# A change to a kernel

A Trainium2 kernel in raw Bass. Each change is traced through the code before it is run; then its result is given, and at the end why.

## The inputs

From the reference program:

~~~python
kernel_name = 'mk_pixart_resid_d1_seqx_r4_a1d9ce'
~~~

The reference program's inputs, by name, type and shape:

~~~text
x: float32 [8, 256, 256]
ctx_1024: float32 [8, 77, 256]
condB_pt: float32 [8]
_lenS2: int32 [8]
L0_xcond_W_a: float32 [256, 256]
L0_xcond_W_c: float32 [256, 512]
L0_ffn_rW1: float32 [128, 256]
L0_ffn_rb1: float32 [128]
L0_ffn_ln_g: float32 [128]
L0_ffn_ln_b: float32 [128]
L0_ffn_rW2: float32 [8, 128]
L0_ffn_rb2: float32 [8]
L0_ffn_qW: float32 [8, 256, 256]
L0_ffn_qb: float32 [8, 256]
L0_ffn_kW: float32 [8, 256, 256]
L0_ffn_kb: float32 [8, 256]
L0_ffn_vW: float32 [8, 256, 256]
L0_ffn_vb: float32 [8, 256]
L0_ffn_oW: float32 [8, 256, 256]
L0_ffn_ob: float32 [8, 256]
~~~

## The kernel

This version passes the check below. Parts that the changes do not touch are left out, as marked.

~~~python
from contextlib import ExitStack
import concourse.bass as bass
from concourse import mybir
ALU = mybir.AluOpType
ACT = mybir.ActivationFunctionType
AX = mybir.AxisListType
F32 = mybir.dt.float32
BF16 = mybir.dt.bfloat16
I32 = mybir.dt.int32
class Step:
    def __init__(self, eng, sem):
        self.eng, self.sem, self.done = eng, sem, 0
    def begin(self, turn, per):
        self.turn, self.per, self.local = turn, per, 0
    def __call__(self, ins, apart=None):
        self.local += 1
        ins.then_inc(self.sem, 1)
        self.eng.wait_ge(self.sem, self.turn * self.per + (self.done + self.local))
        if apart:
            apart(self.eng)
    def end(self, turns):
        assert self.local == self.per, self.local
        self.done += turns * self.per
def pixart_block(nc, x, ctx_e, ctx_t, p_t, src_len, waT, wcT, rw1T, rb1, ln_g, ln_b, rw2T, rb2,
                 qwT, kwT, qkb, vwT, vb, owT, ob, out):
    B, S, E = x.shape
    L = ctx_e.shape[1]
    NE = qwT.shape[0]
    R = rw1T.shape[1]
    H = 16
    D = E // H
    P = 128
    TT = S // P
    KT = E // P
    NT = B * TT
    G = 4
    NG = H // G
    V1 = D + 1
    KR = 6 * D
    KM = KR + 2
    SCALE = float(D) ** -0.5
    WINDOW, DEV_POW, NEG, EPS = 16.0, 128.0, 1e9, 1e-5
    assert TT == 2 and KT == 2 and NG == 4 and E == H * D and NE % 2 == 0 and R == P
    NJ = NE // 2
    HP = P // D
    PARTS = (((0, 1), 0), ((0, 1), 2), ((0,), 4), ((2,), 5)), (((0, 1, 2), 0), ((0, 1), 3), ((0,), 5))
    order = [[m for run, _ in PARTS[n] for m in run] for n in range(2)]
    assert sorted(zip(*order)) == [(0, 0), (0, 1), (0, 2), (1, 0), (1, 1), (2, 0)]
    with ExitStack() as st:
        def sb(name, shape, dt=F32):
            return st.enter_context(nc.sbuf_tensor(name, shape, dt))
        def psum(name):
            return st.enter_context(nc.psum_tensor(name, [P, 512], F32))
        def sem(name):
            return st.enter_context(nc.semaphore(name))
# ... lines 56 to 111 left out
        xs = [sb(f"xs{p}", [P, KT, S]) for p in range(2)]
        wqkv = [sb(f"wqkv{p}", [P, 3, KT, E]) for p in range(2)]
        bqk = sb("bqk", [P, 2 * NE, KT])
        bv = [sb(f"bv{p}", [P, E]) for p in range(2)]
        wo = [sb(f"wo{p}", [P, KT, E]) for p in range(2)]
        x32 = [sb(f"x32{n}", [P, KT, S]) for n in range(2)]
        rest = [sb(f"rest{n}", [P, KT, S]) for n in range(2)]
        parts = [sb(f"parts{n}", [P, 3, KT, S], BF16) for n in range(2)]
        packed = [nc.dram_tensor(f"packed{n}", (3, P, KT * S), BF16).ap() for n in range(2)]
        Qp = [sb(f"Qp{p}", [KM, H, S], BF16) for p in range(2)]
        Kp = [sb(f"Kp{p}", [KM, H, S], BF16) for p in range(2)]
        vaug = [sb(f"vaug{p}", [P, TT, H, V1]) for p in range(2)]
        negm = [sb(f"negm{p}", [P, TT, G]) for p in range(2)]
        mhl = [sb(f"mhl{p}", [P, TT, 2 * G], BF16) for p in range(2)]
        mT = [sb(f"mT{p}", [2 * G, S], BF16) for p in range(2)]
        NP_ = 4
        pexp = [sb(f"pexp{n}", [P, TT, S]) for n in range(NP_)]
        oun = sb("oun", [P, NG, S])
        rcp = sb("rcp", [P, TT, H])
        rgt = sb("rgt", [P, TT, H])
        onm = sb("onm", [P, TT, H, D])
        onT = sb("onT", [P, KT, S])
        NS = 3
        S_BANK, BACK = (0, 1, 2, 1), (4, 2, 4, 2)
        psS = [psum(f"psS{n}") for n in range(NS)]
        psT = [psum(f"psT{n}") for n in range(2)]
        psV = psum("psV")
        psM = [psum("psA"), psum("psB")]
        bank_a, bank_b, bank_c, bank_d = (psS[0], psS[1]), (psS[2], psT[0]), (psT[1], psV), (psM[0], psM[1])
        x_in, const_in, bc_in = sem("x_in"), sem("const_in"), sem("bc_in")
        enc_in = [sem(f"enc_in{q}") for q in range(2)]
        w_in = [sem(f"w_in{p}") for p in range(2)]
        wo_in, mrow_in, stored = sem("wo_in"), sem("mrow_in"), sem("stored")
        xs_in = [sem(f"xs_in{p}") for p in range(2)]
        ident_made, iota_made, pool_step = sem("ident_made"), sem("iota_made"), sem("pool_step")
        dve_step = sem("dve_step")
        masks_made, gauss_arg, gauss_made = sem("masks_made"), sem("gauss_arg"), sem("gauss_made")
        waenc_ps, waenc_made = sem("waenc_ps"), sem("waenc_made")
        var_made, rstd_made = sem("var_made"), sem("rstd_made")
        hn_made, hnT_ps, hnT_made = sem("hn_made"), sem("hnT_ps"), sem("hnT_made")
        score_ps, smax_made, sexp_made = sem("score_ps"), sem("smax_made"), sem("sexp_made")
        al_made, alT_ps, alT_made = sem("al_made"), sem("alT_ps"), sem("alT_made")
        cx_ps, cx_made, co_ps, tanh_made = sem("cx_ps"), sem("cx_made"), sem("co_ps"), sem("tanh_made")
        rh_ps, rh_made, rhT_ps, rhT_made, lg_ps = (sem("rh_ps"), sem("rh_made"), sem("rhT_ps"),
                                                   sem("rhT_made"), sem("lg_ps"))
        lsub_made, lexp_made, gt_made, gT_ps, gT_made, ob_ps, ob_added = (
            sem("lsub_made"), sem("lexp_made"), sem("gt_made"), sem("gT_ps"), sem("gT_made"),
            sem("ob_ps"), sem("ob_added"))
        xT_kept = sem("xT_kept")
        s_ps, max_made, t_ps, exp_made = sem("s_ps"), sem("max_made"), sem("t_ps"), sem("exp_made")
        pv_ps, oun_made = sem("pv_ps"), sem("oun_made")
        misc_ps = [sem("miscA_ps"), sem("miscB_ps")]
        misc_free = [sem("miscA_free"), sem("miscB_free")]
        mhi_made, mhl_made = sem("mhi_made"), sem("mhl_made")
        rcp_made, rgt_made = sem("rcp_made"), sem("rgt_made")
        t1_ps, onm_made, t2_ps, onT_made = sem("t1_ps"), sem("onm_made"), sem("t2_ps"), sem("onT_made")
        hi_made, mid_made, rest_made = sem("hi_made"), sem("mid_made"), sem("rest_made")
        split_made = sem("split_made")
        parts_out, slots_in = sem("parts_out"), sem("slots_in")
        EXTRAS = [[[], [("m", 1, 1)], [("t1", 0, 0)], [("t1", 1, 1)]],
                  [[], [("m", 2, 1), ("t2", 0, 0)], [("o", 0, 1)], []],
                  [[("pq", 0, 0)], [("m", 3, 1)], [], [("pk", 0, 0)]],
                  [[], [("m", 0, 1)], [("v", 0, 0)], []]]
        ROW = [e for quarter in EXTRAS for step in quarter for e in step]
        UNITS = NE * B
        def unit_of(what, g, row):
            return row + {"pq": 2, "pk": 2, "v": 1, "t1": -1, "t2": -1, "o": -1}.get(
                what, 1 if (what, g) == ("m", 0) else 0)
        BEFORE = [("pq", 0, 0), ("pk", 0, 0), ("v", 0, 0), ("pq", 0, 1), ("pk", 0, 1), ("m", 0, 0)]
        bank_of = {(w, g): b for w, g, b in ROW}
        per_row = [sum(b == n for _, _, b in ROW) for n in range(2)]
        ordinal, used = {}, [0, 0]
        for w, g, u in BEFORE + [(w, g, unit_of(w, g, row)) for row in range(UNITS + 1) for w, g, _ in ROW]:
            if 0 <= u < UNITS and (w, g, u) not in ordinal:
                ordinal[(w, g, u)] = used[bank_of[(w, g)]]
                used[bank_of[(w, g)]] += 1
        def use(what, g, u):
            b = bank_of[(what, g)]
            if isinstance(u, int):
                return b, ordinal[(what, g, u)]
            some = 4
            return b, u * per_row[b] + (ordinal[(what, g, some)] - some * per_row[b])
        def bank_written(eng, what, g, u):
            b, n = use(what, g, u)
            eng.wait_ge(misc_ps[b], n + 1)
            return psM[b], misc_free[b]
        def open_bank(pe, what, g, u):
            b, n = use(what, g, u)
            if not (isinstance(n, int) and n == 0):
                pe.wait_ge(misc_free[b], n)
            return psM[b], misc_ps[b]
        def emptied(eng, what, g, u):
            b, n = use(what, g, u)
            eng.wait_ge(misc_free[b], n + 1)
        def rows(eng, quarter):
            quarter(0, 0, 0)
            quarter(0, 1, 0)
            def two_rows(u):
                for n in range(2, 10):
                    if not (isinstance(u, int) and u + n // 4 >= UNITS):
                        quarter(u + n // 4, n % 4, n // 4 % 2)
            with eng.Fori(0, UNITS // 2 - 1) as i:
                two_rows(2 * i)
            two_rows(UNITS - 2)
        def there(u):
            return not isinstance(u, int) or 0 <= u < UNITS
        MIDDLE = [(2, 2), (3, 1)]
        SLOTS_IN = 16 * sum(len(runs) for runs in PARTS)
        S_AHEAD = [(2, 0), (3, 0), (0, 1), (1, 1)]
        block = st.enter_context(nc.Block())
        carried = [0]
        def apart(eng):
            carried[0] += 1
            c = carried[0] % 8
            if eng.engine == nc.vector.engine:
                eng.memset(carry[:, c:c + 1], 0.0)
            else:
                eng.tensor_tensor(carry[:, 8 + c:9 + c], mhalf[:, 0:1], mhalf[:, 0:1], ALU.mult)
        @block.sync
        def _(sp):
            sp.dma_start(acc[:], x.rearrange("b (t p) e -> p (b t) e", p=P)).then_inc(x_in, 16)
            sp.dma_start(pt[:], p_t.partition_broadcast(P)).then_inc(bc_in, 16)
            sp.dma_start(len_i[:], src_len.partition_broadcast(P)).then_inc(bc_in, 16)
            for dst, src in ((encT, ctx_t.rearrange("(k p) n -> p k n", p=P)),
                             (wa, waT.rearrange("(k p) n -> p k n", p=P)),
                             (wc, wcT.rearrange("(k p) n -> p k n", p=P)),
                             (rw1, rw1T.rearrange("(k p) n -> p k n", p=P)),
                             (rw2, rw2T), (obr, ob), (bqk, qkb),
                             (rb1_b, rb1.partition_broadcast(P)), (lng_b, ln_g.partition_broadcast(P)),
                             (lnb_b, ln_b.partition_broadcast(P)), (rb2_b, rb2.partition_broadcast(P))):
                sp.dma_start(dst[:], src).then_inc(const_in, 16)
            for q in range(2):
                sp.dma_start(enc[q][:], ctx_e[q]).then_inc(enc_in[q], 16)
            with sp.Fori(1, B // 2) as i:
                for q in range(2):
                    sp.wait_ge(cx_ps, 2 * i + (q - 1))
                    sp.dma_start(enc[q][:], ctx_e[2 * i + q]).then_inc(enc_in[q], 16)
            def load_qkv(p, jo):
                e = 2 * jo + p
                for n, w in enumerate((qwT, kwT, vwT)):
                    sp.dma_start(wqkv[p][:, n], w[e].rearrange("(k p) o -> p k o", p=P)).then_inc(w_in[p], 16)
                sp.dma_start(bv[p][:], vb[e].partition_broadcast(P)).then_inc(w_in[p], 16)
            def load_o(p, jo):
                sp.dma_start(wo[p][:], owT[2 * jo + p].rearrange("(k p) o -> p k o", p=P)).then_inc(wo_in, 16)
            def load_x(p, b):
                sp.dma_start(xs[p][:], xT[:, b]).then_inc(xs_in[p], 16)
            def send_max(p, g, u):
                emptied(sp, "m", g, u)
                n = 4 * u + g
                if not (isinstance(n, int) and n == 0):
                    sp.wait_ge(mrow_in, 16 * n)
                sp.dma_start(Qp[p][KR:KM, G * g:G * g + G, :], mT[g % 2][:]).then_inc(mrow_in, 16)
            def parts_to_dram(n, low, u):
                if low:
                    sp.wait_ge(split_made, 2 * u + n + 1)
                    sp.dma_start(packed[n][1:3].rearrange("m p f -> p m f"),
                                 parts[n][:, 1:3].rearrange("p m k s -> p m (k s)")).then_inc(parts_out, 16)
                else:
                    sp.wait_ge(hi_made, 2 * u + n + 1)
                    sp.dma_start(packed[n][0], parts[n][:, 0].rearrange("p k s -> p (k s)")).then_inc(parts_out, 16)
            def slots_from_dram(n, p, u):
                for run, at in PARTS[n]:
                    sp.dma_start((Qp, Kp)[n][p][D * at:D * at + D * len(run)].rearrange("p h s -> p (h s)"),
                                 packed[n][run[0]:run[0] + len(run)].rearrange("m (r h) f -> (m r) (h f)", r=D)
                                 ).then_inc(slots_in, 16)
            def before_slots(u):
                sp.wait_ge(parts_out, 64 * u + 64)
                if not (isinstance(u, int) and u < 2):
                    sp.wait_ge(t_ps, H * u - H)
            for p in range(2):
                load_qkv(p, 0)
                load_o(p, 0)
            sp.wait_ge(wo_in, 32)
            sp.wait_ge(xT_kept, B)
            load_x(0, 0)
            load_x(1, 0)
            for u in range(2):
                for n in range(2):
                    parts_to_dram(n, False, u)
                for n in range(2):
                    parts_to_dram(n, True, u)
                if u == 0:
                    before_slots(0)
                    for n in (1, 0):
                        slots_from_dram(n, 0, 0)
                    sp.wait_ge(slots_in, SLOTS_IN)
            send_max(0, 0, 0)
            def row(jo, b, p):
                u = 2 * b + (2 * B * jo + p)
                first, last = (isinstance(b, int) and b == n for n in (0, B - 1))
                if first and p == 1 and jo > 0:
                    sp.wait_ge(wo_in, 32 * (jo + 1))
                one_more = not (last and p == 1 and jo + 1 == NJ)
                two_more = not (last and jo + 1 == NJ)
                if one_more:
                    before_slots(u + 1)
                    slots_from_dram(1, 1 - p, u + 1)
                send_max(p, 1, u)
                if one_more:
                    slots_from_dram(0, 1 - p, u + 1)
                if last and jo + 1 < NJ:
                    load_qkv(p, jo + 1)
                if two_more:
                    load_x(p, 0 if last else b + 1)
                send_max(p, 2, u)
                send_max(p, 3, u)
                if two_more:
                    sp.wait_ge(slots_in, SLOTS_IN * u + 2 * SLOTS_IN)
                    for n in range(2):
                        parts_to_dram(n, False, u + 2)
                if one_more:
                    send_max(1 - p, 0, u + 1)
                if two_more:
                    for n in range(2):
                        parts_to_dram(n, True, u + 2)
                if last and p == 1 and jo + 1 < NJ:
                    emptied(sp, "o", 0, u - 1)
                    load_o(0, jo + 1)
                if first and p == 0 and jo > 0:
                    emptied(sp, "o", 0, u - 1)
                    load_o(1, jo)
            for jo in range(NJ):
                for p in range(2):
                    row(jo, 0, p)
                with sp.Fori(1, B - 1) as b:
                    for p in range(2):
                        row(jo, b, p)
                for p in range(2):
                    row(jo, B - 1, p)
            emptied(sp, "o", 0, UNITS - 1)
            sp.dma_start(out.rearrange("b (t p) e -> p (b t) e", p=P), acc[:]).then_inc(stored, 16)
            sp.wait_ge(stored, 16)
            for p in range(2):
                sp.wait_ge(xs_in[p], 8 * UNITS)
            sp.wait_ge(mrow_in, 16 * NG * UNITS)
            sp.wait_ge(parts_out, 64 * UNITS)
            sp.wait_ge(slots_in, SLOTS_IN * UNITS)
        @block.gpsimd
        def _(pool):
            own = Step(pool, pool_step)
            own.begin(0, 3)
            own(pool.memset(ident[:], 0.0))
            own(pool.affine_select(out=ident[:], in_=ident[:], compare_op=ALU.not_equal, fill=1.0, base=0,
                                   pattern=[[-1, P]], channel_multiplier=1))
            pool.tensor_copy(ident_bf[:], ident[:]).then_inc(ident_made, 1)
            pool.iota(idx[:], pattern=[[1, L]], base=0, channel_multiplier=0,
                      allow_small_or_imprecise_dtypes=True).then_inc(iota_made, 1)
            pool.iota(rank[:], pattern=[[-1, NE]], base=NE, channel_multiplier=0,
                      allow_small_or_imprecise_dtypes=True).then_inc(iota_made, 1)
            for p in range(2):
                pool.memset(vaug[p][:, :, :, D:V1], 1.0)
            own(pool.memset(mhalf[:], -0.5))
            own.end(1)
            with pool.Fori(0, B // 2) as i:
                for n in range(3):
                    for q in range(2):
                        pool.wait_ge(var_made, 6 * i + (2 * n + q + 1))
                        pool.tensor_tensor(rstd[q][:], veps[q][:], mhalf[:], ALU.pow).then_inc(rstd_made, 1)
            def unit(u):
                for n in range(2):
                    pool.wait_ge(hi_made, 2 * u + n + 1)
                    pool.tensor_tensor(rest[n][:], x32[n][:], parts[n][:, 0], ALU.subtract).then_inc(rest_made, 1)
                for n in range(2):
                    pool.wait_ge(mid_made, 2 * u + n + 1)
                    pool.tensor_tensor(parts[n][:, 2], rest[n][:], parts[n][:, 1],
                                       ALU.subtract).then_inc(split_made, 1)
            for u in range(2):
                unit(u)
            with pool.Fori(2, UNITS) as u:
                unit(u)
        @block.tensor
        def _(pe):
            pe.wait_ge(ident_made, 1)
            pe.wait_ge(const_in, 16 * 11)
            half = B * L // 2
            for m in range(KT):
                for c in range(2):
                    for k in range(KT):
                        mm = pe.matmul(psS[0][:, 0:half] if (m, c) == (0, 0) else
                                       [psS[1], psS[2], psT[0]][2 * m + c - 1][:, 0:half],
                                       wa[:, k, m * P:m * P + P], encT[:, k, c * half:c * half + half],
                                       start=(k == 0), stop=(k == KT - 1))
                    mm.then_inc(waenc_ps, 1)
            pe.wait_ge(waenc_made, 4)
            def turn(q):
                for k in range(KT):
                    for t in range(TT):
                        mm = pe.transpose(bank_a[q][:, k * S + t * P:k * S + t * P + P],
                                          hn[q][:, t, k * P:k * P + P], ident[:])
                mm.then_inc(hnT_ps, 1)
            with pe.Fori(0, B // 2) as i:
                for q in range(2):
                    pe.wait_ge(hn_made, 4 * i + (q + 1))
# ... lines 405 to 418 left out
                for q in range(2):
                    pe.wait_ge(alT_made, 2 * i + (q + 1))
                    pe.wait_ge(enc_in[q], 16 * i + 16)
                    for k in range(KT):
                        mm = pe.matmul(bank_c[q][:, k * S:k * S + S], enc[q][:, k * P:k * P + P], alT[q][:],
                                       start=True, stop=True)
                    mm.then_inc(cx_ps, 1)
                for q in range(2):
# ... lines 427 to 448 left out
                for q in range(2):
                    pe.wait_ge(rhT_made, 2 * i + (q + 1))
                    for t in range(TT):
                        mm = pe.matmul(bank_c[q][:, t * NE:t * NE + NE], rhT[q][:, t * P:t * P + P], rw2[:],
                                       start=True, stop=True)
                    mm.then_inc(lg_ps, 1)
            pe.wait_ge(gt_made, 1)
# ... lines 456 to 460 left out
            for b in range(B):
                if b > 1:
                    pe.wait_ge(ob_added, b - 1)
                for t in range(TT):
                    mm = pe.matmul(psM[b % 2][:, t * E:t * E + E], gT[:, TT * b + t, :], obr[:],
                                   start=True, stop=True)
                mm.then_inc(ob_ps, 1)
            pe.wait_ge(ob_added, B)
            def project(what, n, p, u):
                ps, written = open_bank(pe, what, 0, u)
                for m in range(2):
                    for k in range(KT):
                        c = slice(m * P, m * P + P)
                        mm = (pe.matmul(ps[:, m * S:m * S + S], wqkv[p][:, n, k, c], xT[:, u % (2 * B) // 2, k, :],
                                        start=(k == 0), stop=(k == KT - 1)) if n < 2 else
                              pe.matmul(ps[:, m * E:m * E + E], xs[p][:, k, c], wqkv[p][:, n, k, :],
                                        start=(k == 0), stop=(k == KT - 1)))
                mm.then_inc(written, 1)
            def turn_max(g, u):
                pe.wait_ge(mhl_made, 4 * u + g + 1)
                ps, written = open_bank(pe, "m", g, u)
                for t in range(TT):
                    mm = pe.transpose(ps[:].bitcast(BF16)[0:2 * G, t * P:t * P + P], mhl[g % 2][:, t, :], ident_bf[:])
                mm.then_inc(written, 1)
            def scores(p, g, j, u):
                h = G * g + j
                if h == 0:
                    pe.wait_ge(slots_in, SLOTS_IN * u + SLOTS_IN)
                n = H * u + h
                if not (isinstance(n, int) and n < BACK[j]):
                    pe.wait_ge(max_made, n - BACK[j] + 1)
                for t in range(TT):
                    mm = pe.matmul(psS[S_BANK[j]][:, t * S:t * S + S], Qp[p][0:KR, h, t * P:t * P + P],
                                   Kp[p][0:KR, h, :], start=True, stop=True)
                mm.then_inc(s_ps, 1)
            def scores_T(p, h, u):
                n = H * u + h
                if not (isinstance(n, int) and n < 2):
                    pe.wait_ge(exp_made, n - 1)
                for k in range(TT):
                    mm = pe.matmul(psT[h % 2][:, k * S:k * S + S], Kp[p][0:KM, h, k * P:k * P + P],
                                   Qp[p][0:KM, h, :], start=True, stop=True)
                mm.then_inc(t_ps, 1)
            def values(p, h, u):
                g, j = h // G, h % G
                if h == 0:
                    emptied(pe, "v", 0, u)
                if j == 0 and not (isinstance(u, int) and NG * u + g == 0):
                    pe.wait_ge(oun_made, NG * u + g)
                pe.wait_ge(exp_made, H * u + h + 1)
                for k in range(TT):
# ... lines 512 to 516 left out
            def by_token(t, u):
                pe.wait_ge(oun_made, NG * u + NG)
                ps, written = open_bank(pe, "t1", t, u)
                for g in range(NG):
                    mm = pe.transpose(ps[:, g * P:g * P + P], oun[:, g, t * P:t * P + P], ident[:])
                mm.then_inc(written, 1)
            def by_width(u):
                for t in range(TT):
                    emptied(pe, "t1", t, u)
                ps, written = open_bank(pe, "t2", 0, u)
                for k in range(KT):
                    for t in range(TT):
                        mm = pe.transpose(ps[:, k * S + t * P:k * S + t * P + P],
                                          onm[:, t, k * H // KT:(k + 1) * H // KT, :].rearrange("p h d -> p (h d)"),
                                          ident[:])
                mm.then_inc(written, 1)
            def output(p, u):
                emptied(pe, "t2", 0, u)
                ps, written = open_bank(pe, "o", 0, u)
                for t in range(TT):
                    for k in range(KT):
                        mm = pe.matmul(ps[:, t * E:t * E + E], onT[:, k, t * P:t * P + P], wo[p][:, k, :],
                                       start=(k == 0), stop=(k == KT - 1))
                mm.then_inc(written, 1)
            def extra(what, g, p, u):
                if what == "m":
                    turn_max(g, u)
                elif what == "t1":
                    by_token(g, u)
                elif what == "t2":
                    by_width(u)
                elif what == "o":
                    output(p, u)
                else:
                    if what == "pq":
                        pe.wait_ge(w_in[p], 64 * (u // (2 * B)) + 64)
                    elif what == "v":
                        pe.wait_ge(xs_in[p], 8 * (u - p) + 16)
                    project(what, {"pq": 0, "pk": 1, "v": 2}[what], p, u)
            extra("pq", 0, 0, 0)
            extra("pk", 0, 0, 0)
            extra("v", 0, 0, 0)
            extra("pq", 0, 1, 1)
            extra("pk", 0, 1, 1)
            for j in range(G):
                scores(0, 0, j, 0)
            turn_max(0, 0)
            for j in range(G):
                scores(0, 1, j, 0)
            def quarter(u, g, p):
                sg, du = S_AHEAD[g]
                pe.wait_ge(mrow_in, 16 * NG * u + 16 * (g + 1))
                for j in range(G):
                    if there(u + du):
                        scores((p + du) % 2, sg, j, u + du)
                    h = G * g + j
                    scores_T(p, h, u)
                    if j != 2:
                        if h >= 2:
                            values(p, h - 2, u)
                        elif there(u - 1):
                            values(1 - p, H + h - 2, u - 1)
                    for what, eg, _ in EXTRAS[g][j]:
                        v = unit_of(what, eg, u)
                        if there(v):
                            extra(what, eg, (p + unit_of(what, eg, 0)) % 2, v)
                    if j == 2:
                        values(p, h - 2, u)
            rows(pe, quarter)
            values(1, H - 2, UNITS - 1)
            values(1, H - 1, UNITS - 1)
            for what, eg in (("t1", 0), ("t1", 1), ("t2", 0), ("o", 0)):
                extra(what, eg, 1, UNITS - 1)
        @block.scalar
        def _(act):
# ... lines 592 to 599 left out
            def flat(a):
                return a[:].rearrange("p k s -> p (k s)")
            with act.Fori(0, B // 2) as i:
                for q in range(2):
                    act.wait_ge(hnT_ps, 4 * i + (q + 1))
# ... lines 605 to 631 left out
            for n in range(4):
                last = act.activation(gT[:, 4 * n:4 * n + 4, :].rearrange("p a b -> p (a b)"),
                                      [psS[0], psS[1], psS[2], psT[0]][n][0:NE, :], ACT.Copy)
            last.then_inc(gT_made, 1)
            def keep_max(g, u):
                ps, free = bank_written(act, "m", g, u)
                act.activation(mT[g % 2][:], ps[:].bitcast(BF16)[0:2 * G, 0:S], ACT.Copy).then_inc(free, 1)
            def middle(n, u):
                act.wait_ge(rest_made, 2 * u + n + 1)
                act.activation(parts[n][:, 1], rest[n][:], ACT.Copy).then_inc(mid_made, 1)
# ... lines 642 to 645 left out
            def undivided(g, u):
                act.wait_ge(pv_ps, NG * u + g + 1)
                act.activation(oun[:, g, :], psV[:, (g % 2) * S:(g % 2) * S + S], ACT.Copy).then_inc(oun_made, 1)
            def keep_on(u):
                ps, free = bank_written(act, "t2", 0, u)
                act.activation(onT[:].rearrange("p k s -> p (k s)"), ps[:], ACT.Copy).then_inc(free, 1)
            def quarter(u, g, p):
                for j in range(G):
                    h = G * g + j
                    act.wait_ge(t_ps, H * u + h + 1)
                    act.activation(pexp[h % NP_][:].rearrange("p k s -> p (k s)"), psT[h % 2][:],
                                   ACT.Exp, scale=SCALE).then_inc(exp_made, 1)
                    if j == 1:
                        if g > 0:
                            undivided(g - 1, u)
                        elif there(u - 1):
                            undivided(NG - 1, u - 1)
                    if there(u + 2) and (g, j) in MIDDLE:
                        middle(MIDDLE.index((g, j)), u + 2)
                    for what, eg, _ in EXTRAS[g][j]:
                        v = unit_of(what, eg, u)
                        if there(v):
                            if what == "m":
                                keep_max(eg, v)
                            elif what == "t2":
                                keep_on(v)
            rows(act, quarter)
            undivided(NG - 1, UNITS - 1)
            keep_on(UNITS - 1)
        @block.vector
        def _(dve):
# ... lines 677 to 683 left out
            own(dve.tensor_scalar(w_start[:], pt[:], -WINDOW, 0.0, ALU.add, ALU.max))
            own(dve.tensor_scalar(w_end[:], pt[:], WINDOW, None, ALU.add))
            own(dve.tensor_copy(len_f[:], len_i[:]))
            own(dve.tensor_tensor(w_end[:], w_end[:], len_f[:], ALU.min))
            idx_b = idx[:].unsqueeze(1).to_broadcast([P, B, L])
            def per_batch(a):
                return a[:].unsqueeze(2).to_broadcast([P, B, L])
# ... lines 691 to 700 left out
            def stats_of(tiles, q):
                for t in range(TT):
                    last = dve.bn_stats(stats[q][:, t, :], tiles[t])
                own(last, apart)
                for t in range(TT):
                    last = dve.bn_aggr(mv[q][:, t, :], stats[q][:, t, :])
                own(last)
                dve.tensor_scalar(veps[q][:], mv[q][:, :, 1], EPS, None, ALU.add).then_inc(var_made, 1)
            def normalise(dst, tiles, n, i, q):
                dve.wait_ge(rstd_made, 6 * i + (2 * n + q + 1))
                for t in range(TT):
                    last = dve.tensor_scalar(dst[:, t, :], tiles[t], mv[q][:, t, 0:1], rstd[q][:, t:t + 1],
                                             ALU.subtract, ALU.mult)
                return last
            with dve.Fori(0, B // 2) as i:
                own.begin(i, 32)
                tiles = [[acc[:, TT * (2 * i + q) + t, :] for t in range(TT)] for q in range(2)]
# ... lines 718 to 723 left out
                for q in range(2):
# ... lines 725 to 729 left out
                    own(dve.tensor_tensor(sc[q][:], sc[q][:], fb_, ALU.add))
                    dve.tensor_reduce(smx[q][:], sc[q][:], AX.X, ALU.max, negate=True).then_inc(smax_made, 1)
                for q in range(2):
                    dve.wait_ge(sexp_made, 4 * i + (TT * q + TT))
# ... lines 734 to 749 left out
                for q in range(2):
# ... lines 751 to 753 left out
                    own(dve.tensor_tensor(rh[q][:], rh[q][:], lnb_b[:].unsqueeze(1).to_broadcast([P, TT, R]), ALU.add))
                    dve.tensor_scalar(rh[q][:], rh[q][:], 0.0, None, ALU.max).then_inc(rh_made, 1)
                for q in range(2):
                    dve.wait_ge(lg_ps, 2 * i + (q + 1))
# ... lines 758 to 761 left out
            def per_token(a):
                return a[:].unsqueeze(2).to_broadcast([P, NT, NE])
# ... lines 764 to 771 left out
            def pick(src, top, one_hot):
                own(dve.tensor_reduce(top[:], src[:], AX.X, ALU.max))
                own(dve.tensor_tensor(eq[:], src[:], per_token(top), ALU.is_equal))
                own(dve.tensor_tensor(eq[:], eq[:], rank_b, ALU.mult))
                own(dve.tensor_reduce(r3[:], eq[:], AX.X, ALU.max))
                own(dve.tensor_tensor(one_hot[:], eq[:], per_token(r3), ALU.is_equal))
# ... lines 778 to 789 left out
            for q in range(2):
                last = dve.tensor_copy(
                    gates[:].rearrange("p (j b q t) -> p q j b t", j=NJ, b=B, q=2)[:, q],
                    gt[:].rearrange("p (b t) (j q) -> p q j b t", b=B, j=NJ)[:, q])
            own(last)
            own.end(1)
            for b in range(B):
# ... lines 797 to 800 left out
            def keep_32(what, n, u):
                ps, free = bank_written(dve, what, 0, u)
                if not (isinstance(u, int) and u == 0):
                    dve.wait_ge(split_made, 2 * u)
                    dve.wait_ge(parts_out, 64 * u)
                e = 2 * (u // (2 * B)) + u % 2
                dve.tensor_tensor(x32[n][:], ps[:].rearrange("p (k s) -> p k s", k=KT),
                                  bqk[:, bass.ds(NE * n + e, 1), :].rearrange("p o k -> p k o")
                                  .to_broadcast([P, KT, S]), ALU.add).then_inc(free, 1)
                emptied(dve, what, 0, u)
                dve.tensor_copy(parts[n][:, 0], x32[n][:]).then_inc(hi_made, 1)
            def keep_v(p, u):
                ps, free = bank_written(dve, "v", 0, u)
                dve.tensor_tensor(vaug[p][:, :, :, 0:D], ps[:].rearrange("p (t h d) -> p t h d", t=TT, h=H),
                                  bv[p][:].rearrange("p (h d) -> p h d", h=H).unsqueeze(1)
                                  .to_broadcast([P, TT, H, D]), ALU.add).then_inc(free, 1)
            def head_max(g, j, u):
                dve.wait_ge(s_ps, 16 * u + G * g + j + 1)
                dve.tensor_reduce(negm[g % 2][:, :, j], psS[S_BANK[j]][:].rearrange("p (t s) -> p t s", t=TT), AX.X,
                                  ALU.max, negate=True).then_inc(max_made, 1)
            def split_max(g, u):
                dve.wait_ge(max_made, 16 * u + G * g + G)
                dve.tensor_copy(mhl[g % 2][:, :, 0:G], negm[g % 2][:]).then_inc(mhi_made, 1)
                dve.wait_ge(mhi_made, 4 * u + g + 1)
                dve.tensor_tensor(mhl[g % 2][:, :, G:2 * G], negm[g % 2][:], mhl[g % 2][:, :, 0:G],
                                  ALU.subtract).then_inc(mhl_made, 1)
            keep_32("pq", 0, 0)
            keep_32("pk", 1, 0)
            keep_v(0, 0)
            keep_32("pq", 0, 1)
            keep_32("pk", 1, 1)
            for g in range(2):
                for j in range(G):
                    head_max(g, j, 0)
                split_max(g, 0)
            def divide(t, u):
                ps, free = bank_written(dve, "t1", t, u)
                heads = ps[:].rearrange("p (h c) -> p h c", h=H)
                dve.reciprocal(rcp[:, t, :], heads[:, :, D]).then_inc(rcp_made, 1)
                dve.wait_ge(rcp_made, 2 * u + t + 1)
                dve.tensor_scalar(rgt[:, t, :], rcp[:, t, :], gates[:, bass.ds(TT * u + t, 1)], None,
                                  ALU.mult).then_inc(rgt_made, 1)
                dve.wait_ge(rgt_made, 2 * u + t + 1)
                dve.tensor_tensor(onm[:, t], heads[:, :, 0:D],
                                  rgt[:, t, :].unsqueeze(2).to_broadcast([P, H, D]), ALU.mult).then_inc(free, 1)
            def accumulate(b, u):
                ps, free = bank_written(dve, "o", 0, u)
                a = acc[:, bass.ds(TT * b, TT), :]
                dve.tensor_tensor(a, a, ps[:].rearrange("p (t e) -> p t e", t=TT), ALU.add).then_inc(free, 1)
            def quarter(u, g, p):
                sg, du = S_AHEAD[g]
                for j in range(G):
                    if there(u + du):
                        head_max(sg, j, u + du)
                    if j == G - 1 and there(u + du):
                        split_max(sg, u + du)
                    for what, eg, _ in EXTRAS[g][j]:
                        v = unit_of(what, eg, u)
                        if there(v):
                            vp = (p + unit_of(what, eg, 0)) % 2
                            if what == "t1":
                                divide(eg, v)
                            elif what == "o":
                                accumulate((v - vp) % (2 * B) // 2, v)
                            elif what == "v":
                                keep_v(vp, v)
                            elif what == "pq":
                                keep_32("pq", 0, v)
                            elif what == "pk":
                                keep_32("pk", 1, v)
            rows(dve, quarter)
            divide(0, UNITS - 1)
            divide(1, UNITS - 1)
            accumulate(B - 1, UNITS - 1)
def kernel(**inputs):
    import numpy as np
    import concourse.bacc as bacc
    from concourse.bass_utils import run_bass_kernel_spmd
    def turned(a):
        return np.ascontiguousarray(np.swapaxes(a, -1, -2))
    def by_row(w):
        n, e_out, e_in = w.shape
        return np.ascontiguousarray(w.reshape(n, hp, kt, d, e_in).transpose(0, 4, 2, 3, 1).reshape(n, e_in, e_out))
    heads, kt = 16, 2
    i = {k: np.asarray(v) for k, v in inputs.items()}
    f = {n: i["L0_ffn_" + n] for n in ("rW1", "rb1", "ln_g", "ln_b", "rW2", "rb2", "qW", "qb", "kW", "kb",
                                       "vW", "vb", "oW", "ob")}
    ctx = i["ctx_1024"]
    d = f["qW"].shape[1] // heads
    hp = heads // kt
    arrays = {
# ... lines 892 to 896 left out
        "rw2T": turned(f["rW2"]), "rb2": f["rb2"],
        "qwT": by_row(f["qW"]), "kwT": by_row(f["kW"]),
        "qkb": np.ascontiguousarray(np.stack([f["qb"], f["kb"]]).reshape(-1, hp, kt, d)
                                    .transpose(3, 1, 0, 2).reshape(128, -1, kt)),
        "vwT": turned(f["vW"]), "vb": f["vb"], "owT": turned(f["oW"]), "ob": f["ob"],
    }
    nc = bacc.Bacc("TRN2", target_bir_lowering=False, num_devices=1)
    args = {n: nc.dram_tensor("in_" + n, a.shape, mybir.dt.from_np(a.dtype), kind="ExternalInput").ap()
            for n, a in arrays.items()}
    out = nc.dram_tensor("out_0", i["x"].shape, F32, kind="ExternalOutput").ap()
# ... lines 907 to 910 left out
~~~

## The check

Each version is built for the chip and then run in the instruction-level simulator with its race detector on. The run must end, and the outputs must be finite and agree with the reference within bounds. A version can fail by a data race, a semaphore race, a deadlock, NaN or inf, wrong values, a read of memory that it has not written, or a refusal by the build. The simulator fills memory that was never written with NaN and refuses most reads of bytes that still belong to an earlier tile. The race detector takes semaphore waits and drains, with what follows from them, as order. Queue order serves between TensorE's matmuls and transposes, except in the row-tile case below; on another engine it does not order a compute instruction's write after an earlier compute instruction's read, whatever the distance. It also counts as data races, when nothing orders them, two engines on one PSUM bank and 32-partition quadrant, reads included; two matmuls from different row tiles of one tiling mode into one bank and quadrant; and two Pool instructions in which different Q7 cores both read or both write the same 16 partitions, the cores being counted from each operand's start partition. A wait on an engine's compute instruction covers its earlier compute instructions. Most reads of SBUF or PSUM bytes last written under another tensor's name are refused, padding included.

## Change 1, to the kernel above

~~~diff
--- before.py
+++ after.py
@@ -140,7 +140,7 @@
         bank_a, bank_b, bank_c, bank_d = (psS[0], psS[1]), (psS[2], psT[0]), (psT[1], psV), (psM[0], psM[1])
         x_in, const_in, bc_in = sem("x_in"), sem("const_in"), sem("bc_in")
         enc_in = [sem(f"enc_in{q}") for q in range(2)]
-        w_in = [sem(f"w_in{p}") for p in range(2)]
+        wqk_in, wv_in = [sem(f"wqk_in{p}") for p in range(2)], [sem(f"wv_in{p}") for p in range(2)]
         wo_in, mrow_in, stored = sem("wo_in"), sem("mrow_in"), sem("stored")
         xs_in = [sem(f"xs_in{p}") for p in range(2)]
         ident_made, iota_made, pool_step = sem("ident_made"), sem("iota_made"), sem("pool_step")
@@ -168,10 +168,10 @@
         hi_made, mid_made, rest_made = sem("hi_made"), sem("mid_made"), sem("rest_made")
         split_made = sem("split_made")
         parts_out, slots_in = sem("parts_out"), sem("slots_in")
-        EXTRAS = [[[], [("m", 1, 1)], [("t1", 0, 0)], [("t1", 1, 1)]],
-                  [[], [("m", 2, 1), ("t2", 0, 0)], [("o", 0, 1)], []],
-                  [[("pq", 0, 0)], [("m", 3, 1)], [], [("pk", 0, 0)]],
-                  [[], [("m", 0, 1)], [("v", 0, 0)], []]]
+        EXTRAS = [[[], [("m", 1, 1)], [("pq", 0, 0)], [("t1", 0, 1)]],
+                  [[("t1", 1, 0)], [("m", 2, 1)], [("pk", 0, 0)], [("t2", 0, 1)]],
+                  [[], [("m", 3, 0)], [("o", 0, 1)], []],
+                  [[], [("m", 0, 0)], [("v", 0, 1)], []]]
         ROW = [e for quarter in EXTRAS for step in quarter for e in step]
         UNITS = NE * B
         def unit_of(what, g, row):
@@ -210,12 +210,13 @@
                 for n in range(2, 10):
                     if not (isinstance(u, int) and u + n // 4 >= UNITS):
                         quarter(u + n // 4, n % 4, n // 4 % 2)
-            with eng.Fori(0, UNITS // 2 - 1) as i:
+            with eng.Fori(0, UNITS // 2 - 2) as i:
                 two_rows(2 * i)
-            two_rows(UNITS - 2)
+            for u in (UNITS - 4, UNITS - 2):
+                two_rows(u)
         def there(u):
             return not isinstance(u, int) or 0 <= u < UNITS
-        MIDDLE = [(2, 2), (3, 1)]
+        MIDDLE = [(1, 0), (2, 1)]
         SLOTS_IN = 16 * sum(len(runs) for runs in PARTS)
         S_AHEAD = [(2, 0), (3, 0), (0, 1), (1, 1)]
         block = st.enter_context(nc.Block())
@@ -246,11 +247,13 @@
                 for q in range(2):
                     sp.wait_ge(cx_ps, 2 * i + (q - 1))
                     sp.dma_start(enc[q][:], ctx_e[2 * i + q]).then_inc(enc_in[q], 16)
-            def load_qkv(p, jo):
+            def load_qk(p, jo):
+                for n, w in enumerate((qwT, kwT)):
+                    sp.dma_start(wqkv[p][:, n], w[2 * jo + p].rearrange("(k p) o -> p k o", p=P)).then_inc(wqk_in[p], 16)
+            def load_v(p, jo):
                 e = 2 * jo + p
-                for n, w in enumerate((qwT, kwT, vwT)):
-                    sp.dma_start(wqkv[p][:, n], w[e].rearrange("(k p) o -> p k o", p=P)).then_inc(w_in[p], 16)
-                sp.dma_start(bv[p][:], vb[e].partition_broadcast(P)).then_inc(w_in[p], 16)
+                sp.dma_start(wqkv[p][:, 2], vwT[e].rearrange("(k p) o -> p k o", p=P)).then_inc(wv_in[p], 16)
+                sp.dma_start(bv[p][:], vb[e].partition_broadcast(P)).then_inc(wv_in[p], 16)
             def load_o(p, jo):
                 sp.dma_start(wo[p][:], owT[2 * jo + p].rearrange("(k p) o -> p k o", p=P)).then_inc(wo_in, 16)
             def load_x(p, b):
@@ -269,8 +272,8 @@
                 else:
                     sp.wait_ge(hi_made, 2 * u + n + 1)
                     sp.dma_start(packed[n][0], parts[n][:, 0].rearrange("p k s -> p (k s)")).then_inc(parts_out, 16)
-            def slots_from_dram(n, p, u):
-                for run, at in PARTS[n]:
+            def slots_from_dram(n, p, runs):
+                for run, at in PARTS[n][runs]:
                     sp.dma_start((Qp, Kp)[n][p][D * at:D * at + D * len(run)].rearrange("p h s -> p (h s)"),
                                  packed[n][run[0]:run[0] + len(run)].rearrange("m (r h) f -> (m r) (h f)", r=D)
                                  ).then_inc(slots_in, 16)
@@ -279,7 +282,8 @@
                 if not (isinstance(u, int) and u < 2):
                     sp.wait_ge(t_ps, H * u - H)
             for p in range(2):
-                load_qkv(p, 0)
+                load_qk(p, 0)
+                load_v(p, 0)
                 load_o(p, 0)
             sp.wait_ge(wo_in, 32)
             sp.wait_ge(xT_kept, B)
@@ -293,7 +297,7 @@
                 if u == 0:
                     before_slots(0)
                     for n in (1, 0):
-                        slots_from_dram(n, 0, 0)
+                        slots_from_dram(n, 0, slice(None))
                     sp.wait_ge(slots_in, SLOTS_IN)
             send_max(0, 0, 0)
             def row(jo, b, p):
@@ -305,25 +309,28 @@
                 two_more = not (last and jo + 1 == NJ)
                 if one_more:
                     before_slots(u + 1)
-                    slots_from_dram(1, 1 - p, u + 1)
+                    slots_from_dram(1, 1 - p, slice(0, 1))
                 send_max(p, 1, u)
                 if one_more:
-                    slots_from_dram(0, 1 - p, u + 1)
-                if last and jo + 1 < NJ:
-                    load_qkv(p, jo + 1)
+                    slots_from_dram(1, 1 - p, slice(1, None))
+                    slots_from_dram(0, 1 - p, slice(None))
+                send_max(p, 2, u)
                 if two_more:
                     load_x(p, 0 if last else b + 1)
-                send_max(p, 2, u)
+                if last and jo + 1 < NJ:
+                    load_v(p, jo + 1)
+                if jo + 1 < NJ and (isinstance(b, int) and (b, p) in ((B - 2, 1), (B - 1, 0))):
+                    load_qk(1 - p, jo + 1)
+                if two_more:
+                    sp.wait_ge(slots_in, SLOTS_IN * u + 2 * SLOTS_IN)
+                    parts_to_dram(0, False, u + 2)
+                    parts_to_dram(0, True, u + 2)
+                    parts_to_dram(1, False, u + 2)
                 send_max(p, 3, u)
                 if two_more:
-                    sp.wait_ge(slots_in, SLOTS_IN * u + 2 * SLOTS_IN)
-                    for n in range(2):
-                        parts_to_dram(n, False, u + 2)
+                    parts_to_dram(1, True, u + 2)
                 if one_more:
                     send_max(1 - p, 0, u + 1)
-                if two_more:
-                    for n in range(2):
-                        parts_to_dram(n, True, u + 2)
                 if last and p == 1 and jo + 1 < NJ:
                     emptied(sp, "o", 0, u - 1)
                     load_o(0, jo + 1)
@@ -333,11 +340,12 @@
             for jo in range(NJ):
                 for p in range(2):
                     row(jo, 0, p)
-                with sp.Fori(1, B - 1) as b:
+                with sp.Fori(1, B - 2) as b:
                     for p in range(2):
                         row(jo, b, p)
-                for p in range(2):
-                    row(jo, B - 1, p)
+                for b in (B - 2, B - 1):
+                    for p in range(2):
+                        row(jo, b, p)
             emptied(sp, "o", 0, UNITS - 1)
             sp.dma_start(out.rearrange("b (t p) e -> p (b t) e", p=P), acc[:]).then_inc(stored, 16)
             sp.wait_ge(stored, 16)
@@ -371,7 +379,6 @@
                 for n in range(2):
                     pool.wait_ge(hi_made, 2 * u + n + 1)
                     pool.tensor_tensor(rest[n][:], x32[n][:], parts[n][:, 0], ALU.subtract).then_inc(rest_made, 1)
-                for n in range(2):
                     pool.wait_ge(mid_made, 2 * u + n + 1)
                     pool.tensor_tensor(parts[n][:, 2], rest[n][:], parts[n][:, 1],
                                        ALU.subtract).then_inc(split_made, 1)
@@ -549,8 +556,9 @@
                     output(p, u)
                 else:
                     if what == "pq":
-                        pe.wait_ge(w_in[p], 64 * (u // (2 * B)) + 64)
+                        pe.wait_ge(wqk_in[p], 32 * (u // (2 * B)) + 32)
                     elif what == "v":
+                        pe.wait_ge(wv_in[p], 32 * (u // (2 * B)) + 32)
                         pe.wait_ge(xs_in[p], 8 * (u - p) + 16)
                     project(what, {"pq": 0, "pk": 1, "v": 2}[what], p, u)
             extra("pq", 0, 0, 0)
~~~

### Trace

1. The diff, in order.
 - `w_in` is split into `wqk_in` and `wv_in`.
 - EXTRAS is reordered: "pq" goes to (g0,j2), "t1" to (g0,j3) and (g1,j0), "pk" to (g1,j2), "t2" to (g1,j3), "o" to (g2,j2), "v" to (g3,j2). The banks psM[0] and psM[1] are reassigned.
 - `rows` runs `Fori(0, UNITS // 2 - 2)` and then two static `two_rows`.
 - MIDDLE becomes [(1,0),(2,1)].
 - The loaders become `load_qk` and `load_v`.
 - `slots_from_dram` takes a slice of runs.
 - `row` on SP is reordered, and batch B-2 is peeled.
 - Pool's `unit` merges its two loops.
 - PE waits on `wqk_in` and `wv_in`.

2. Weight semaphores. `load_qk` does two DMAs of 16 per table and p, which gives 32 per jo, and `32 * (u // (2 * B)) + 32` agrees. `load_v` does two as well (weights and bias), also 32. Both are fully waited. `load_qk(1-p)` at (B-2, p=1) refills table 0 after `send_max(p,2,u)`. The last "pk" with the old table 0 is in row (B-2, 0), earlier on PE than the m2 transpose that `emptied` covers. `load_v(p)` in row (B-1,p) follows `send_max(p,2,u)`, a bank-1 count past v(u), so both PE's and DVE's reads are over. These overwrites are ordered.

3. Split pipeline. Pool now does rest[0], split 0, rest[1], split 1. ACT's `middle(0)` at (1,0) needs rest_made 2(u+2)+1, which comes from pq at (0,2). `middle(1)` at (2,1) needs pk at (1,2) and Pool's rest[1], which itself waits for the hi of that pk and, behind split 0, for middle(0). There is no cycle. SP's `parts_to_dram(0,True,u+2)` waits for split_made 2(u+2)+1, which the merged loop reaches before part 1. SP reaches `send_max(p,3,u)` after hi of part 1, whose source (g1) precedes the g3 wait. `slots_in` at SLOTS_IN*u+2*SLOTS_IN covers units 0 to u+1, so `packed` is free to be rewritten.

4. Oun. Could `undivided(0,u)` at ACT (1,1) overwrite oun[0] while `by_token(1,u-1)` reads it at PE (1,0)? ACT has first waited for t_ps of h=5, issued by PE after that transpose. TensorE matmuls complete in program order, so the read is over.

5. Bank ordinals. Bank 0 holds t1_1, pq, pk, m3, m0 (5 per row) and bank 1 holds m1, t1_0, m2, t2, o, v (6). BEFORE gives v0=0 on bank 1. Row 0: m1=1, m2=2, v1=3. Row 1: m1=4, t1_0(0)=5, m2=6, t2(0)=7, o(0)=8, v2=9. The affine forms are t2: 6u+7, o: 6u+8, v: 6u-3. For v1 this gives 3 and for o(0) it gives 8, so real units agree. For pq the form is 5u-6, but pq2 has ordinal 5; row 0's g0 is static and uses the table, so that closes.

6. The last trips. The symbolic loop stops at i = UNITS/2-3, where its last quarters are row UNITS-4, with pq for UNITS-2, which exists. The final rows are integers and `there` prunes them. The end is handled.

7. The first trip. `quarter(0,0,0)` and `quarter(0,1,0)` are static, but row 0's g=2 and g=3 come from `two_rows(2 * i)` with i=0, where u is a loop expression. `there` is `return not isinstance(u, int) or 0 <= u < UNITS`, so it is True for every expression. Does anything with a negative unit offset now sit in g2 or g3? Yes: `("o", 0, 1)` is in (2,2), with offset -1. Before, all of t1, t2 and o were in g0 and g1, where row 0 is static and prunes them. So at i=0 an output of unit -1 is really executed by PE and DVE, though `ordinal` counts no such use.

8. PE for that phantom. `emptied(pe,"t2",0,-1)` waits for misc_free[1] >= 2, and `open_bank` for "o" also waits for 6*(-1)+8 = 2. PE passed mrow_in 48 at the start of g2, which needs m2(0) emptied, so misc_free[1] is already 3. PE proceeds: `onT[:, k, ...]` is multiplied by wo into psM[1], and misc_ps[1] goes from 3 to 4. The `t2` of unit -1 was pruned in static g1, so in the printed code nothing has written onT; the operand is NaN fill.

9. DVE for it. `accumulate` calls `bank_written(dve,"o",0,-1)`, which waits for misc_ps[1] >= 3. That value was reached by m2(0)'s transpose, not by the phantom matmuls, which bring 4. DVE's own preceding wait is in `head_max(0,2,u+1)`: s_ps >= 16+0+2+1 = 19, incremented by `scores` at the start of PE's step (2,2), before `scores_T` and the extra. So nothing orders DVE's read of all of psM[1] against PE's four accumulating groups there. TensorE writing and VectorE reading one PSUM bank and quadrant is a collision in the Trainium skill, and it asks for semaphore guarding by bank and quadrant.

10. Does a later line close it? PE's next bank-1 use is v1: `open_bank` waits for misc_free[1] >= 3, already met before DVE's phantom increment to 4. So PE may write v1 while `accumulate` still reads psM[1]. DVE's `keep_v` for v1 waits for misc_ps[1] >= 4, met by the phantom alone, so it may read v1's bank during the projection. Each later bank-1 count is one too high, so waits pass one use early throughout. Extra increments do not cause a hang.

11. The value side. The phantom adds to acc at (2i-2) % (2B) // 2, nominally batch B-1, whatever the bank holds. That would be NaN from onT if PE has finished, or stale numbers if not. Either spoils the result besides the race. How a negative loop expression is lowered is not shown.

12. Weighing. The end of the loop, weights, pool order and SP order close. Row 0's symbolic g2 runs an output for unit -1. The unordered PE/DVE use of psM[1] is certain on every schedule, because the waits themselves are one short, and it repeats. NaN from the unwritten onT is the close rival, since the matmul that reads it is one side of the race. The forecast is a failure, most likely reported as a data race on the psM[1] bank, with NaN as second.

Verdict before the run: it fails with a data race (chance of passing: 4 in 100).

### Result

The version read memory that it had not written, or went out of bounds.

~~~text
RuntimeError: Attempt to read data for sbuf tensor onT (id: 113) accessed memory that's uninitialized
~~~

## Trying a fix

Steps 7 and 8 found this fault: `onT` in the message is the operand of the unit -1 output, run by `("o", 0, 1)` at quarter 2 of symbolic row 0. The repair must build all of row 0 with integers, so `there` prunes it and `EXTRAS` keeps its order.

~~~diff
--- before.py
+++ after.py
@@ -205,8 +205,8 @@
             eng.wait_ge(misc_free[b], n + 1)
         def rows(eng, quarter):
-            quarter(0, 0, 0)
-            quarter(0, 1, 0)
+            for g in range(4):
+                quarter(0, g, 0)
             def two_rows(u):
-                for n in range(2, 10):
+                for n in range(4, 12):
                     if not (isinstance(u, int) and u + n // 4 >= UNITS):
                         quarter(u + n // 4, n % 4, n // 4 % 2)
~~~

Row 0 is static, and each trip runs rows 2i+1 and 2i+2 whole, so the lowest symbolic output is unit 0, with ordinal 8 = 6*0+8. The last symbolic row is UNITS-4, whose "pq" unit UNITS-2 exists; the static tail runs the other three rows. Parity stays `n // 4 % 2`. The bank counts, split pipeline and weight reloads close when recounted. What remains is a fault in the left-out prologue or one that the early stop hid. Chance of passing: 87 in 100.

The patched version passed the check.

The pass confirms that no engine runs an output for unit -1 once row 0 is built from integers; the patched version was not run on a chip. The patch cures the fault and adds no semaphore wait. It keeps the new `EXTRAS`, the bank assignment and the loader order. The number of quarters emitted outside the loop stays at 16: two more stand before the loop and two fewer after it. The try's "must build all of row 0" is too strong: by the code, `quarter(0, 2, 0)` alone made static, with the range moved by one, would also prune the output of unit -1, because no extra with a negative offset sits in quarter 3. The pass does not show the race on `psM[1]` separately. No other printed place needs the same repair.

## Why change 1 failed

The check's rule on unwritten memory decides the case. The waits do not keep PE from the read: `emptied(pe, "t2", 0, -1)` needs 6·(-1)+7+1 = 2, `open_bank` needs 6·(-1)+8 = 2, and both are met. Before the change the extras with a negative unit offset, "t1", "t2" and "o", sat in quarters 0 and 1, which were static for row 0 and so pruned.

By the code a chip would be harmed too: the spurious product, or whatever `psM[1]` held before it, is added into `acc`, and bank 1's counts run one use ahead.

The trace in hindsight. Step 12 went wrong, after step 8 had reached the failing read. Step 8 called the operand "NaN fill", and step 12 ranked the unordered use of `psM[1]` first as "certain on every schedule". The check lists "a read of memory that it has not written" as its own failure, and that read is just as certain. The race pair includes the phantom matmuls themselves, and they cannot run without first reading `onT`. In this run the read was reported before any race, as the message shows.

Step 9 also miscounts: `output` issues four matmuls in two accumulation groups, one per t, not four groups. Step 10 is wrong that PE may write v1 while the phantom `accumulate` still reads `psM[1]`: before v1, `scores` at PE's step (3,1) waits for `max_made` >= 16 + 5 - 2 + 1 = 20, which is `head_max(0, 3, 1)`, and DVE runs that after `accumulate`. Its other claim, that `keep_v` for v1 may read during the projection, stands. Step 1 lists "v" among the moves, but "v" was at (g3,j2) before the change too; only its bank differs.

The second fault, DVE's wait for `misc_ps[1]` >= 3 being met by m2's transpose, is supported by the numbers. No run shows it. It vanishes in the patched version, where no output for unit -1 is issued.

To carry over. When pipeline work with a negative unit offset moves to a later quarter, check that the peeled static part still covers every quarter where it must be pruned. If a phantom operation survives, weigh a read of its never-written operand as a failure of its own, beside any race its result would cause.
